# A change to a kernel

A Trainium2 kernel in raw Bass. Each change is traced through the code before it is run; then its result is given, and at the end why.

## The inputs

From the reference program:

~~~python
kernel_name = 'mk_decoder_preln_d4_seqx_r8_040d6f'
~~~

The reference program's inputs, by name, type and shape:

~~~text
x: float32 [8, 128, 128]
ctx_1024: float32 [8, 128, 128]
mask_BxS2_bf1: bool [8, 128]
L0_attn_ln_w: float32 [128]
L0_attn_ln_b: float32 [128]
L0_attn_W_in: float32 [128, 512]
L0_attn_conv_w: float32 [256, 1, 4]
L0_attn_conv_b: float32 [256]
L0_attn_W_xproj: float32 [256, 136]
L0_attn_W_dt: float32 [8, 256]
L0_attn_b_dt: float32 [256]
L0_attn_A_log: float32 [256, 64]
L0_attn_D: float32 [256]
L0_attn_W_out: float32 [256, 128]
L0_xattn_W_q: float32 [128, 128]
L0_xattn_W_kv: float32 [128, 256]
L0_xattn_W_c: float32 [128, 128]
L0_ffn_gate_weight: float32 [8, 128]
L0_ffn_w_gate: float32 [8, 64, 128]
L0_ffn_w_up: float32 [8, 64, 128]
L0_ffn_w_down: float32 [8, 128, 64]
L0_ffn_ws_gate: float32 [128, 128]
L0_ffn_ws_up: float32 [128, 128]
L0_ffn_ws_down: float32 [128, 128]
L1_attn_qkv_w: float32 [384, 128]
L1_attn_qkv_b: float32 [384]
L1_attn_proj_w: float32 [128, 128]
L1_attn_proj_b: float32 [128]
L1_attn_rel_pos_emb: float32 [255, 128]
L1_xattn_W: float32 [128, 256]
L1_xattn_b: float32 [128]
L1_ffn_Wg: float32 [128, 16]
L1_ffn_bg: float32 [16]
L1_ffn_bias: float32 [16]
L1_ffn_W1: float32 [16, 128, 256]
L1_ffn_b1: float32 [16, 256]
L1_ffn_W2: float32 [16, 256, 128]
L1_ffn_b2: float32 [16, 128]
L2_attn_wq: float32 [128, 128]
L2_attn_wk: float32 [128, 32]
L2_attn_wv: float32 [128, 32]
L2_attn_wo: float32 [128, 128]
L2_xattn_w_sim: float32 [384]
L2_xattn_b_sim: float32 [1]
L2_xattn_W_qv: float32 [512, 128]
L2_xattn_b_qv: float32 [128]
L2_ffn_ln1_w: float32 [128]
L2_ffn_ln1_b: float32 [128]
L2_ffn_ln2_w: float32 [128]
L2_ffn_ln2_b: float32 [128]
L2_ffn_Wqkv: float32 [128, 384]
L2_ffn_bqkv: float32 [384]
L2_ffn_Wo: float32 [128, 128]
L2_ffn_bo: float32 [128]
L2_ffn_gate_W: float32 [128, 8]
L2_ffn_fc1_w: float32 [8, 512, 128]
L2_ffn_fc1_b: float32 [8, 512]
L2_ffn_fc2_w: float32 [8, 128, 512]
L2_ffn_fc2_b: float32 [8, 128]
L3_attn_W_attn: float32 [128, 256]
L3_attn_b_attn: float32 [256]
L3_attn_W_k2: float32 [128, 128]
L3_attn_b_k2: float32 [128]
L3_attn_W_proj: float32 [128, 128]
L3_attn_b_proj: float32 [128]
L3_xattn_Wq: float32 [128, 128]
L3_xattn_bq: float32 [128]
L3_xattn_Wk: float32 [128, 128]
L3_xattn_bk: float32 [128]
L3_xattn_Wv: float32 [128, 128]
L3_xattn_bv: float32 [128]
L3_xattn_Wo: float32 [128, 128]
L3_xattn_bo: float32 [128]
L3_ffn_shared_up: float32 [512, 128]
L3_ffn_shared_gate: float32 [512, 128]
L3_ffn_shared_down: float32 [128, 512]
L3_ffn_routed_up: float32 [7, 512, 128]
L3_ffn_routed_gate: float32 [7, 512, 128]
L3_ffn_routed_down: float32 [7, 128, 512]
L3_ffn_router_w: float32 [7, 128]
~~~

## The kernel

This version passes the check below. Parts that the changes do not touch are left out, as marked.

~~~python
from contextlib import ExitStack
import numpy as np
import concourse.bass as bass
from concourse import mybir
F32 = mybir.dt.float32
BF16 = mybir.dt.bfloat16
U8 = mybir.dt.uint8
U32 = mybir.dt.uint32
I32 = mybir.dt.int32
ACT = mybir.ActivationFunctionType
ALU = mybir.AluOpType
AX = mybir.AxisListType
B, S, D = 8, 128, 128
T = B * S
HALF = 512
H, DH = 16, 8
HG = 4
# ... lines 18 to 22 left out
IC = INNER // 128
# ... lines 24 to 29 left out
        self.sem, self.n, self.i, self.k = sem, 0, None, 0
    def inc(self, instruction):
        instruction.then_inc(self.sem, 1)
        if self.i is None:
            self.n += 1
            return self.n
        self.k += 1
        return self.i * self.per + (self.n + self.k)
    def done(self, engine, instruction):
        engine.wait_ge(self.sem, self.inc(instruction))
# ... lines 40 to 47 left out
        self.sem, self.n, self.base = sem, 0, 0
# ... lines 49 to 54 left out
    def __init__(self, sem, depth, spare=0):
        self.sem, self.depth, self.spare = sem, depth, spare
# ... lines 57 to 93 left out
class Model:
    def __init__(self, nc, ctx, dram):
        self.nc, self.dram = nc, dram
        self.n_norm = self.n_attn = self.n_tail = self.n_moe = self.n_route = 0
        def sb(name, shape, dt=F32):
            return ctx.enter_context(nc.sbuf_tensor(name, shape, dt))
        def sem(name):
            return ctx.enter_context(nc.semaphore(name))
        self.X = sb("X", [S, B, D])
        self.XN = sb("XN", [S, B, D])
        self.XNT = sb("XNT", [D, T])
        self.CT = sb("CT", [D, T])
        self.CTOK = sb("CTOK", [S, B, D])
# ... lines 107 to 130 left out
        self.dve_steps, self.pool_steps = Steps(sem("dve_steps")), Steps(sem("pool_steps"))
# ... lines 132 to 137 left out
        self.proj, self.evac = sem("proj"), sem("evac")
        self.n_proj = self.n_evac = self.n_values = 0
# ... lines 140 to 151 left out
        self.sb, self.sem = sb, sem
# ... lines 153 to 160 left out
    def w(self, name, rows=slice(0, 128)):
        for table, pack in ((MAMBA_AT, self.mamba_pack), (SMALL_AT, self.small_pack)):
            if name in table:
                at, n = table[name]
                return pack[rows, at:at + n]
        raise KeyError(name)
    def row(self, name):
        at, n = ROWS_AT[name]
        return self.row_pack[:, at:at + n]
def bcast_mid(ap, n):
    return ap.unsqueeze(1).to_broadcast([ap.shape[0], n, ap.shape[1]])
def bcast_last(ap, n):
    return ap.unsqueeze(2).to_broadcast([ap.shape[0], ap.shape[1], n])
def keep_awake(nc, m, out, times):
    for _ in range(times):
        nc.tensor.matmul(out, m.identb[:], bcast_mid(m.identb[:], HG), start=True, stop=True)
# ... lines 177 to 180 left out
        def _(sp):
            sp.dma_start(m.X[:], d["x"]).then_inc(m.loaded_x, 16)
            sp.dma_start(m.mamba_pack[:], d["mamba"]).then_inc(m.loaded_mamba, 16)
            sp.dma_start(m.row_pack[:], d["rows"].to_broadcast([128, ROWS_N])).then_inc(m.loaded_rest, 16)
            sp.dma_start(m.CT[:], d["ctx_feat"]).then_inc(m.loaded_rest, 16)
            sp.dma_start(m.CTOK[:], d["ctx_tok"]).then_inc(m.loaded_rest, 16)
            sp.dma_start(m.rel[:], d["rel_pos"]).then_inc(m.loaded_rest, 16)
            sp.dma_start(m.mask8[:], d["mask"].to_broadcast([128, T])).then_inc(m.loaded_rest, 16)
        @block.gpsimd
        def _(pool):
            nc.gpsimd.memset(m.neghalf[:], -0.5)
        @block.tensor
        def _(pe):
            for ring in m.rings["tensor"]:
                pe.sem_inc(ring.sem, ring.start)
        @block.scalar
        def _(act):
            for ring in m.rings["scalar"]:
                act.sem_inc(ring.sem, ring.start)
        @block.vector
        def _(dve):
            for ring in m.rings["vector"]:
                dve.sem_inc(ring.sem, ring.start)
            m.dve_steps.inc(nc.vector.memset(m.q_mask[:], 0.0))
            m.dve_steps.done(dve, nc.vector.memset(m.k_mask[:], 0.0))
            nc.vector.memset(m.q_mask[32:33, :], 1.0)
            nc.vector.memset(m.k_mask[32:33, :], BIG)
            dve.wait_ge(m.loaded_x, 16)
            dve.wait_ge(m.loaded_mamba, 16)
            nc.vector.tensor_copy(m.identb[:], m.w("ident"))
def norm_stage(nc, m, src, dst, weight=None, bias=None):
    with ExitStack() as ctx:
        norm = Norm(nc, m, ctx, src, dst, weight, bias)
        norm.emit(ctx.enter_context(nc.Block()))
class Norm:
    def __init__(self, nc, m, ctx, src, dst, weight=None, bias=None, ps=None):
        n = m.n_norm
        m.n_norm += 1
        self.nc, self.m, self.n, self.src, self.dst, self.weight, self.bias = nc, m, n, src, dst, weight, bias
        self.stats = ctx.enter_context(nc.sbuf_tensor(f"stats{n}", [S, B, 6], F32))
        self.mv = ctx.enter_context(nc.sbuf_tensor(f"mv{n}", [S, B, 2], F32))
        self.ve = ctx.enter_context(nc.sbuf_tensor(f"ve{n}", [S, B], F32))
        self.rstd = ctx.enter_context(nc.sbuf_tensor(f"rstd{n}", [S, B], F32))
        self.ps = ps if ps is not None else ctx.enter_context(nc.psum_tensor(f"norm_ps{n}", [D, T], F32))
    def emit(self, block, complete=None):
        nc, m, n, src, dst, ps = self.nc, self.m, self.n, self.src, self.dst, self.ps
        stats, mv, ve, rstd, weight, bias = self.stats, self.mv, self.ve, self.rstd, self.weight, self.bias
        HB = B // 2
# ... lines 229 to 261 left out
        def _(pool):
            for half in range(2):
                bs = slice(half * HB, (half + 1) * HB)
                pool.wait_ge(m.stats_ready, 2 * n + half + 1)
                nc.gpsimd.tensor_tensor(rstd[:, bs], ve[:, bs], m.neghalf[:, bs], ALU.pow).then_inc(m.rstd_ready, 1)
        @block.tensor
        def _(pe):
            pe.wait_ge(m.stats_ready, 2 * n + 1)
            keep_awake(nc, m, ps[:, HALF:], 8)
            for b in range(B):
                pe.wait_ge(m.normed, n * B + b + 1)
                t = nc.tensor.transpose(ps[:, b * S:(b + 1) * S], dst[:, b, :], m.w("ident"))
                if b % 4 == 3:
                    t.then_inc(m.turned, 1)
                if b < 4:
                    keep_awake(nc, m, ps[:, HALF:], 1)
        @block.scalar
        def _(act):
            act.wait_ge(m.turned, 2 * n + 2)
            copy_turned(nc.scalar, 1)
def project(nc, m, jobs):
    with ExitStack() as ctx:
        ps = [ctx.enter_context(nc.psum_tensor(f"proj_ps{m.n_proj}_{i}", [128, HALF], F32)) for i in range(4)]
        block = ctx.enter_context(nc.Block())
        base_p, base_e = m.n_proj, m.n_evac
# ... lines 287 to 291 left out
        def _(pe):
            for u, (j, half) in enumerate(units):
                weights, sources = jobs[j][1:3]
                if u >= 4:
                    pe.wait_ge(m.evac, base_e + u - 3)
                for i, (w, s) in enumerate(zip(weights, sources)):
                    t = nc.tensor.matmul(ps[u % 4][0:w.shape[1], :], w, s[:, cols(half)], start=(i == 0),
                                         stop=(i == len(weights) - 1))
                t.then_inc(m.proj, 1)
# ... lines 301 to 331 left out
        self.bank = {(0, 0): PT[0], (1, 0): PT[1], (0, 1): PO, (1, 1): back, (2, 0): scores[2], (2, 1): scores[3]}
# ... lines 333 to 365 left out
    def add(self, pool, j, half):
        out = self.out(j, half).rearrange("p (b s) -> p b s", b=B // 2)
        pool.wait_ge(self.taken.sem, self.taken.at(self.at(j, half)))
        self.nc.gpsimd.tensor_tensor(out, out, self.swapped[j][half][:], ALU.add
                                     ).then_inc(self.ready.sem, self.ready.by(1))
# ... lines 371 to 377 left out
        self.nc.scalar.activation(self.out(j, half), self.flat(self.bank[j, half]), ACT.Identity, bias=self.parts[j][3]
                                  ).then_inc(self.ready.sem, self.ready.by(1))
# ... lines 380 to 407 left out
class Output:
    def __init__(self, nc, m, weight, bias_row=None, bias_times=1.0, target=None, norm=None):
        self.nc, self.m, self.weight, self.bias_row, self.bias_times = nc, m, weight, bias_row, bias_times
        self.Y = m.X if target is None else target
        self.norm = norm or (m.X, m.XN)
# ... lines 413 to 419 left out
        t = self.nc.tensor.transpose(self.turned_bank[b // 4][:, b % 4, :], self.m.O[:, b, :], self.m.w("ident"))
# ... lines 421 to 439 left out
    def add(self, dve, half):
        dve.wait_ge(self.projected.sem, self.projected.at(half + 1))
        if half == 0:
            dve.wait_ge(self.m.dve_steps.sem, self.m.dve_steps.n)
        bs = slice(4 * half, 4 * half + 4)
        return self.m.dve_steps.sem, self.m.dve_steps.inc(
            self.nc.vector.tensor_tensor(self.Y[:, bs, :], self.Y[:, bs, :], self.sum_bank[half], ALU.add))
def attend(nc, m, QT, KT, O, bias, beside=None, inputs=None, output=None, mixed=None):
# ... lines 448 to 451 left out
    with ExitStack() as ctx:
        sb = lambda name, shape, dt=F32: ctx.enter_context(nc.sbuf_tensor(f"{name}_a{call}", shape, dt))
        ps = lambda name, shape: ctx.enter_context(nc.psum_tensor(f"{name}{call}", shape, F32))
        KH = [sb(f"KH{i}", [D, HG, S]) for i in range(2)]
        shifted = [sb(f"shifted{i}", [S, HG, S]) for i in range(4)]
        PTs = [sb(f"PTs{i}", [S, HG, S]) for i in range(4)]
# ... lines 458 to 469 left out
        block = ctx.enter_context(nc.Block())
        ident = m.w("ident")
# ... lines 472 to 497 left out
        def _(pe):
# ... lines 499 to 526 left out
            def weigh(u):
# ... lines 528 to 608 left out
        def _(dve):
# ... lines 610 to 619 left out
            def normalise(b):
# ... lines 621 to 625 left out
                if mixed is not None:
                    m.dve_steps.done(dve, t)
                    P, weight = mixed
# ... lines 629 to 657 left out
        def _(act):
            def exp(u):
# ... lines 660 to 662 left out
                for j in range(HG):
                    t = nc.scalar.activation(shifted[u % 4][:, j, :], scores[u % 4][:, j, :], ACT.Exp, scale=-1.0,
                                             bias=nmax[:, u % 4, j:j + 1])
# ... lines 666 to 693 left out
def out_project(nc, m, O, weight, bias_row=None, bias_times=1.0, target=None, norm=None):
# ... lines 695 to 697 left out
    with ExitStack() as ctx:
        OT = ctx.enter_context(nc.sbuf_tensor(f"OT{n}", [D, T], F32))
        ps = ctx.enter_context(nc.psum_tensor(f"tail_t{n}", [D, T], F32))
        py = ctx.enter_context(nc.psum_tensor(f"tail_y{n}", [S, B, D], F32))
        norm = Norm(nc, m, ctx, *(norm or (m.X, m.XN)))
        block = ctx.enter_context(nc.Block())
        base_p, base_e = m.n_proj, m.n_evac
        m.n_proj += 4
        m.n_evac += 2
        halves = [slice(0, HALF), slice(HALF, T)]
        @block.tensor
        def _(pe):
            for b in range(B):
                t = nc.tensor.transpose(ps[:, b * S:(b + 1) * S], O[:, b, :], m.w("ident"))
                if b % 4 == 3:
                    t.then_inc(m.proj, 1)
            for b in range(B):
                if b % 4 == 0:
                    pe.wait_ge(m.evac, base_e + b // 4 + 1)
                t = nc.tensor.matmul(py[:, b, :], OT[:, b * S:(b + 1) * S], weight, start=True, stop=True)
                if b % 4 == 3:
                    t.then_inc(m.proj, 1)
        @block.scalar
        def _(act):
            for half in range(2):
                act.wait_ge(m.proj, base_p + half + 1)
                nc.scalar.activation(OT[:, halves[half]], ps[:, halves[half]], ACT.Copy).then_inc(m.evac, 1)
        @block.vector
        def _(dve):
            if bias_row is not None:
                m.dve_steps.done(dve, nc.vector.scalar_tensor_tensor(
                    out=Y[:], in0=bcast_mid(bias_row, B), scalar=bias_times, in1=Y[:], op0=ALU.mult, op1=ALU.add))
        def add(dve, half):
            dve.wait_ge(m.proj, base_p + 3 + half)
            bs = slice(4 * half, 4 * half + 4)
            return m.dve_steps.sem, m.dve_steps.inc(
                nc.vector.tensor_tensor(Y[:, bs, :], Y[:, bs, :], py[:, bs, :], ALU.add))
        norm.emit(block, add)
def add_products(nc, m, terms, bias_row=None):
    with ExitStack() as ctx:
        py = ctx.enter_context(nc.psum_tensor(f"sum_y{m.n_proj}", [S, B, D], F32))
        norm = Norm(nc, m, ctx, m.X, m.XN)
        block = ctx.enter_context(nc.Block())
# ... lines 741 to 743 left out
        def _(pe):
            for b in range(B):
                for k, (source, w) in enumerate(terms):
                    t = nc.tensor.matmul(py[:, b, :], source(b), w, start=(k == 0), stop=(k == len(terms) - 1))
                if b % 4 == 3:
                    t.then_inc(m.proj, 1)
        @block.vector
        def _(dve):
            if bias_row is not None:
                m.dve_steps.done(dve, nc.vector.tensor_tensor(m.X[:], m.X[:], bcast_mid(bias_row, B), ALU.add))
        def add(dve, half):
            dve.wait_ge(m.proj, base + half + 1)
            bs = slice(4 * half, 4 * half + 4)
            return m.dve_steps.sem, m.dve_steps.inc(
                nc.vector.tensor_tensor(m.X[:, bs, :], m.X[:, bs, :], py[:, bs, :], ALU.add))
# ... lines 759 to 763 left out
        sb = lambda name, shape, dt=F32: outer.enter_context(nc.sbuf_tensor(name, shape, dt))
# ... lines 765 to 793 left out
def mamba_inputs(nc, m, u, gate, delta, du, A, A_pairs, D_order, B2, C2, Cz, du_stored, spread):
    with ExitStack() as ctx:
        sb = lambda name, shape, dt=F32: ctx.enter_context(nc.sbuf_tensor(name, shape, dt))
        ps = lambda name, rows=128: ctx.enter_context(nc.psum_tensor(name, [rows, HALF], F32))
# ... lines 798 to 800 left out
        low, e, w, ln_w = (m.small_pack[:, k * IC * T:(k + 1) * IC * T].rearrange("p (c t) -> p c t", c=IC)
# ... lines 802 to 816 left out
        HB = B // 2
        halves = range(2)
        block = ctx.enter_context(nc.Block())
# ... lines 820 to 872 left out
        def _(act):
# ... lines 874 to 885 left out
            for h in halves:
# ... lines 887 to 894 left out
                for c in range(IC):
                    act.wait_ge(delta_done, h * IC + c + 1)
                    nc.scalar.activation(delta[:, c, cols[h]], Dp[c][:], ACT.Identity,
                                         bias=m.w("b_dt")[:, c:c + 1]).then_inc(delta_copied, 1)
# ... lines 899 to 950 left out
                nc.gpsimd.tensor_scalar(diagonal[:, k, :], m.w("ident"), conv_w[:, 1, k:k + 1], None, ALU.mult
                                        ).then_inc(diagonal_ready, 1)
# ... lines 953 to 960 left out
def scan_block(nc, m, u, gate, delta, du, A_pairs, D_order, B2, C2, Cz, du_stored, spread):
    UNITS, PER, DEEP = B * IC, 8, 3
    TURNS = [0, 10, 21, 32]
    TILES = UNITS * PER
    with ExitStack() as ctx:
        sb = lambda name, shape, dt=F32: ctx.enter_context(nc.sbuf_tensor(name, shape, dt))
# ... lines 967 to 971 left out
        decay = [ctx.enter_context(nc.psum_tensor(f"decay{k}", [128, 2, 4, S], F32)) for k in range(DEEP)]
        Y = ctx.enter_context(nc.psum_tensor("Y", [128, 4, 2, PAIRS], F32))
        py = decay[2][:].rearrange("p s i t -> p (s i) t")
        norm = Norm(nc, m, ctx, m.X, m.XN, ps=decay[0][:].rearrange("p s i t -> p (s i t)"))
# ... lines 976 to 990 left out
        block = ctx.enter_context(nc.Block())
# ... lines 992 to 1096 left out
                        t = nc.tensor.transpose(table_ps[:, c * 128:(c + 1) * 128], table[:, c, :], m.w("ident"))
# ... lines 1098 to 1123 left out
        def _(act):
# ... lines 1125 to 1145 left out
            for k in range(TILES + 11):
# ... lines 1147 to 1159 left out
                if k == TILES + 3:
                    act.wait_ge(scanned, free(2))
                    nc.scalar.activation(mask, m.mask8[:], ACT.Copy).then_inc(widened, 1)
# ... lines 1163 to 1169 left out
        def add(dve, half):
            if half == 1:
                gate_at(dve, IC - 1, B - 1, B)
            dve.wait_ge(m.proj, base + half + 1)
            bs = slice(4 * half, 4 * half + 4)
            return m.dve_steps.sem, m.dve_steps.inc(
                nc.vector.tensor_tensor(m.X[:, bs, :], m.X[:, bs, :], py[:, bs, :], ALU.add))
# ... lines 1177 to 1199 left out
        def _(pool):
            pool.wait_ge(m.loaded_small, 16)
class Route:
    def __init__(self, nc, m, ctx, E, weight, kind, comb, rows=(), onehot=None, ps=None):
# ... lines 1204 to 1208 left out
        sb = lambda name, shape, dt=F32: ctx.enter_context(nc.sbuf_tensor(f"{name}_r{n}", shape, dt))
        self.val, self.eq = sb("val", [S, B, EP]), sb("eq", [S, B, EP])
        self.best, self.index = sb("best", [S, B, 8]), sb("index", [S, B, 8], U32)
        self.indexf, self.wt, self.tmp = sb("indexf", [S, B, 2]), sb("wt", [S, B, 2]), sb("tmp", [S, B])
        self.ps = ps if ps is not None else ctx.enter_context(nc.psum_tensor(f"logits{n}", [S, B, EP], F32))
    def emit(self, block):
        nc, m, n, E, EP, kind, comb = self.nc, self.m, self.n, self.E, self.EP, self.kind, self.comb
        val, eq, best, index, indexf = self.val, self.eq, self.best, self.index, self.indexf
        wt, tmp, ps = self.wt, self.tmp, self.ps
# ... lines 1218 to 1279 left out
        def _(pe):
            for b in range(B):
                t = nc.tensor.matmul(ps[:, b, 0:E], m.XNT[:, b * S:(b + 1) * S], self.weight, start=True, stop=True)
            t.then_inc(m.logits_done, 1)
        @block.scalar
        def _(act):
# ... lines 1286 to 1288 left out
            elif kind == "softmax_all":
                act.wait_ge(m.dve_steps.sem, v["shifted"])
                t = nc.scalar.activation(val[:, :, 0:E], val[:, :, 0:E], ACT.Exp)
            else:
                act.wait_ge(m.dve_steps.sem, v["second"])
                t = nc.scalar.activation(tmp[:], tmp[:], ACT.Exp)
            t.then_inc(m.route_exped, 1)
def sparse_stage(nc, m, layer, routed, FC, kind, func, weights, source, rows=(), b2=None, gated=False, last=False,
                 residual=None, affine=None):
    E, EP = routed, 16 if routed > 8 else 8
# ... lines 1299 to 1302 left out
    F = FC * 128
# ... lines 1304 to 1312 left out
    with ExitStack() as ctx:
        sb = lambda name, shape, dt=F32: ctx.enter_context(nc.sbuf_tensor(f"{name}_s{call}", shape, dt))
        bank = lambda name: ctx.enter_context(nc.psum_tensor(f"{name}_s{call}", [128, HALF], F32))
        sem = lambda name: m.tally(name)
# ... lines 1317 to 1322 left out
        W = [space[:, i * WIDTH:(i + 1) * WIDTH] for space in dead for i in range(space.shape[1] // WIDTH)]
        W += [sb(f"W{i}", [128, WIDTH])[:] for i in range(2)]
        DEEP = len(W)
# ... lines 1326 to 1329 left out
        G = [bank(f"G{i}") for i in range(UPS)]
        turned_ps = [bank(f"turned{i}") for i in range(TURNS)]
        Y = [bank(f"Y{i}") for i in range(2)]
        if gated:
            U = [bank(f"U{i}") for i in range(2)]
# ... lines 1335 to 1343 left out
        norm = None if last else Norm(nc, m, ctx, m.X, m.XN)
# ... lines 1345 to 1357 left out
        steps = m.dve_steps
        rank = turned_ps[0]
        four = lambda t: t[:].rearrange("p (j d) -> p j d", j=4)
        halves = [slice(0, B // 2), slice(B // 2, B)]
        cols = lambda half: slice(half * HALF, (half + 1) * HALF)
        block = ctx.enter_context(nc.Block())
        if residual is not None:
            residual_added = sem("residual_added")
            @block.gpsimd
            def _(pool):
                nc.gpsimd.tensor_tensor(m.X[:], m.X[:], residual[:], ALU.add).then_inc(residual_added.sem, residual_added.by(1))
        route.emit(block)
        @block.sync
        def _(sp):
# ... lines 1372 to 1394 left out
            if last:
                for half in range(2):
                    sp.wait_ge(combined.sem, combined.at(half + 1))
                    sp.dma_start(m.dram["out"][:, halves[half], :], m.X[:, halves[half], :]).then_inc(m.stored, 16)
# ... lines 1399 to 1486 left out
                    t = nc.tensor.transpose(norm.ps[0:EP, b * S:(b + 1) * S], comb[:, b, :], m.w("ident"))
# ... lines 1488 to 1510 left out
        def _(act):
            for k in range(2):
                nc.scalar.activation(rows_out[:, k, :, 0:D], source[:], ACT.Copy).then_inc(copied_out.sem, copied_out.by(1))
# ... lines 1514 to 1520 left out
            else:
# ... lines 1522 to 1525 left out
                for j in range(NB):
# ... lines 1527 to 1529 left out
                    for fc in range(FC):
                        t = nc.scalar.activation(hid[j % HIDS][:, fc, :], G[j % UPS][:, fc * 128:(fc + 1) * 128], func,
                                                 bias=W[j % DEEP][:, down + F + fc:down + F + fc + 1])
                    t.then_inc(acted.sem, acted.by(1))
        @block.vector
        def _(dve):
# ... lines 1536 to 1562 left out
            def copy_turned(q):
# ... lines 1564 to 1573 left out
            def weigh(j):
                dve.wait_ge(downed.sem, downed.at(j + 1))
                nc.vector.tensor_scalar(xs[:, j, 0:D], Y[j % 2][:, 0:D], xs[:, j, D + 1:D + 2], None,
                                        ALU.mult).then_inc(y_weighed.sem, y_weighed.by(1))
# ... lines 1578 to 1609 left out
        def combine(dve, half):
# ... lines 1611 to 1613 left out
            nc.vector.tensor_tensor(x, x, back[:, 1, halves[half], :], ALU.add).then_inc(combined.sem, combined.by(1))
# ... lines 1615 to 1617 left out
            def _(dve):
                for half in range(2):
                    combine(dve, half)
        else:
            norm.emit(block, combine)
def ffn0_stage(nc, m):
# ... lines 1624 to 1627 left out
    with ExitStack() as ctx:
        sb = lambda name, shape, dt=F32: ctx.enter_context(nc.sbuf_tensor(f"{name}_f0", shape, dt))
# ... lines 1630 to 1634 left out
        with ExitStack() as inner:
            psum = lambda name: [inner.enter_context(nc.psum_tensor(f"{name}_f0_{i}", [128, HALF], F32))
                                 for i in range(2)]
            G, U, P = psum("G"), psum("U"), psum("P")
            route = Route(nc, m, inner, 8, m.w("L0f_router"), "sigmoid", comb[:])
            block = inner.enter_context(nc.Block())
            base_p, base_e = m.n_proj, m.n_evac
# ... lines 1642 to 1647 left out
            def _(pe):
                for u, (c, half) in enumerate(units):
                    if u >= 2:
                        pe.wait_ge(m.evac, base_e + u - 1)
                    for ps, w in ((G, wg), (U, wu)):
                        t = nc.tensor.matmul(ps[u % 2][:], w[:, at(c)], m.XNT[:, cols(half)], start=True, stop=True)
                    t.then_inc(m.proj, 1)
                    if u == 5:
                        pe.wait_ge(m.dve_steps.sem, route.comb_value)
# ... lines 1657 to 1668 left out
            def _(act):
                for u, (c, half) in enumerate(units):
                    act.wait_ge(m.proj, base_p + u + 1)
                    nc.scalar.activation(hid[:, c, cols(half)], G[u % 2][:], ACT.Silu)
                    nc.scalar.activation(up[:, c, cols(half)], U[u % 2][:], ACT.Copy).then_inc(m.evac, 1)
            @block.gpsimd
            def _(pool):
                for u, (c, half) in enumerate(units):
                    pool.wait_ge(m.evac, base_e + u + 1)
                    x = hid[:, c, cols(half)]
                    nc.gpsimd.tensor_tensor(x, x, up[:, c, cols(half)], ALU.mult).then_inc(hid_ready, 1)
            @block.vector
            def _(dve):
# ... lines 1682 to 1685 left out
                for half in range(2):
                    dve.wait_ge(m.comb_turned, k + half + 1)
                    nc.vector.tensor_copy(combT[0:8, cols(half)], P[half][0:8, :]).then_inc(m.comb_copied, 1)
                for u, (c, half) in enumerate(spreads):
# ... lines 1690 to 1692 left out
                    nc.vector.tensor_tensor(x, x, P[u % 2][:], ALU.mult).then_inc(spread_used, 1)
        add_products(nc, m, [((lambda b, c=c: hid[:, c, b * S:(b + 1) * S]), wd[:, at(c)]) for c in range(C)])
def cross_attention0(nc, m):
    m.V = m.sb("V", [S, B, H, 32])
    m.pos_parts = [m.sb(f"pos_part{k}", [S, H, S], BF16) for k in range(3)]
    with ExitStack() as ctx:
        sb = lambda name, shape, dt=F32: ctx.enter_context(nc.sbuf_tensor(f"{name}_x0", shape, dt))
        QT, KT = sb("QT", [D, T]), sb("KT", [D, T])
        four = lambda a: (lambda half: a[:, half * (B // 2):(half + 1) * (B // 2), :])
        inputs = Inputs(nc, m, [(QT, m.XNT, m.w("L0x_q"), m.w("L0x_qs")), (KT, m.CT, m.w("L0x_k"), m.w("L0x_ks"))],
                        m.CT, m.w("L0x_v"), turn=(four(m.masked_cos), four(m.masked_sin)), fresh=True)
        def hidden(g, b):
            at = slice(b * S, (b + 1) * S)
            return [(m.q_mask[0:64, at], bcast_mid(m.k_mask[0:64, at], HG))]
        def split_bias(pool, k):
            if k == 0:
                pool.wait_ge(m.bias_loaded, 16)
                m.pool_steps.done(pool, nc.gpsimd.tensor_tensor(m.pos_bias[:], bcast_mid(m.w("causal_flip"), H),
                                                                m.pos_bias[:], ALU.subtract))
            elif k < 4:
                part = m.pos_parts[k - 1]
                m.pool_steps.done(pool, nc.gpsimd.tensor_copy(part[:], m.pos_bias[:]))
                if k < 3:
                    m.pool_steps.done(pool, nc.gpsimd.tensor_tensor(m.pos_bias[:], m.pos_bias[:], part[:],
                                                                    ALU.subtract))
        attend(nc, m, QT, KT, m.O, bias=hidden, beside=split_bias, inputs=inputs, output=Output(nc, m, m.w("L0x_o")))
def attention1(nc, m):
    with ExitStack() as ctx:
        sb = lambda name, shape, dt=F32: ctx.enter_context(nc.sbuf_tensor(f"{name}_a1", shape, dt))
        QT, KT = sb("QT", [D, T]), sb("KT", [D, T])
        inputs = Inputs(nc, m, [(QT, m.XNT, m.w("L1a_q"), m.w("L1a_bq")), (KT, m.XNT, m.w("L1a_k"), m.w("L1a_bk"))],
                        m.XNT, m.w("L1a_v"), m.row("L1a_bv"))
        attend(nc, m, QT, KT, m.O,
               bias=lambda g, b: [(m.flipb[:], part[:, g * HG:(g + 1) * HG, :]) for part in m.pos_parts],
               inputs=inputs, output=Output(nc, m, m.w("L1a_o"), m.row("L1a_bo")))
def mix_stage1(nc, m):
    add_products(nc, m, [((lambda b: m.XNT[:, b * S:(b + 1) * S]), m.w("L1x_w1")),
                         ((lambda b: m.ctx_mean[:, b:b + 1].to_broadcast([D, S])), m.w("L1x_w2"))],
                 bias_row=m.row("L1x_b"))
def ffn1_stage(nc, m):
    sparse_stage(nc, m, "L1f", 16, 2, "softmax_two", ACT.Relu, m.dram["L1f_w"], m.XN,
                 rows=(m.row("L1f_bg"), m.row("L1f_bias")), b2=m.w("L1f_b2", slice(0, 16)))
def attention2(nc, m):
    with ExitStack() as ctx:
        sb = lambda name, shape, dt=F32: ctx.enter_context(nc.sbuf_tensor(f"{name}_a2", shape, dt))
        QT, KT = sb("QT", [D, T]), sb("KT", [D, T])
        inputs = Inputs(nc, m, [(QT, m.XNT, m.w("L2a_q"), m.w("L2a_qs")), (KT, m.XNT, m.w("L2a_k"), m.w("L2a_ks"))],
                        m.XNT, m.w("L2a_v"),
# ... lines 1741 to 1851 stand in the diff
        sb = lambda name, shape, dt=F32: ctx.enter_context(nc.sbuf_tensor(f"{name}_b2", shape, dt))
        QT, KT = sb("QT", [D, T]), sb("KT", [D, T])
        inputs = Inputs(nc, m, [(QT, m.XNT, m.w("L2f_q"), m.w("L2f_bq")), (KT, m.XNT, m.w("L2f_k"), m.w("L2f_bk"))],
                        m.XNT, m.w("L2f_v"), m.row("L2f_bv"))
        attend(nc, m, QT, KT, m.O, bias=m.causal, inputs=inputs,
               output=Output(nc, m, m.w("L2f_o"), m.row("L2f_bo"), target=m.XN,
                             norm=(m.XN, m.O, m.w("L2n2_w"), m.w("L2n2_b"))))
    sparse_stage(nc, m, "L2f", 8, 4, "softmax_two", ACT.Gelu, m.dram["L2f_w"], m.O,
                 b2=m.w("L2f_b2", slice(0, 8)), residual=m.XN, affine=(m.w("L2n2_w"), m.w("L2n2_b")))
def attention3(nc, m):
    with ExitStack() as ctx:
        sb = lambda name, shape, dt=F32: ctx.enter_context(nc.sbuf_tensor(f"{name}_a3", shape, dt))
        QT, KT, K2T = sb("QT", [D, T]), sb("KT", [D, T]), sb("K2T", [D, T])
        O2 = sb("O2", [S, B, D])
        inputs = Inputs(nc, m, [(QT, m.XNT, m.w("L3a_q"), m.w("L3a_bq")), (KT, m.XNT, m.w("L3a_k"), m.w("L3a_bk")),
                                (K2T, m.XNT, m.w("L3a_k2"), m.w("L3a_bk2"))])
        attend(nc, m, QT, KT, m.O, bias=m.causal, inputs=inputs)
        with ExitStack() as inner:
            later = inner.enter_context(nc.psum_tensor("later", [S, B, D], F32))
            base = m.n_proj
            m.n_proj += 1
            with nc.Block() as block:
                @block.tensor
                def _(pe):
                    for b in range(B):
                        t = nc.tensor.transpose(later[0:S - 1, b, :], m.XNT[:, b * S + 1:(b + 1) * S], m.w("ident"))
                    t.then_inc(m.proj, 1)
                @block.vector
                def _(dve):
                    dve.wait_ge(m.proj, base + 1)
                    v4 = lambda a: a.rearrange("p b (h d) -> p b h d", h=H)
                    for b in range(B):
                        heads = lambda a: a[0:S - 1, b, :].rearrange("p (h d) -> p h d", h=H)
                        nc.vector.tensor_tensor(m.V[0:S - 1, b, :, 0:DH], heads(later), heads(m.O), ALU.subtract)
        attend(nc, m, QT, K2T, O2, bias=m.strict, mixed=(m.O, m.w("row1")),
               output=Output(nc, m, m.w("L3a_o"), m.row("L3a_bo"), bias_times=2.0))
def autocorrelation3(nc, m):
    steps = m.dve_steps
    TOP = 4
    with ExitStack() as outer:
        sb = lambda name, shape, dt=F32: outer.enter_context(nc.sbuf_tensor(f"{name}_x3", shape, dt))
        fq, fq_swapped, fk, fv = (sb(name, [S, T]) for name in ("fq", "fq_swapped", "fk", "fv"))
        same, swapped = sb("same", [S, T]), sb("swapped", [S, T])
        sums, sums_swapped = sb("sums", [S, B * H]), sb("sums_swapped", [S, B * H])
        corr, best, index = sb("corr", [128, S]), sb("best", [128, 8]), sb("index", [128, 8], U32)
# ... lines 1897 to 1902 left out
        base_p, base_e = m.n_proj, m.n_evac
# ... lines 1904 to 1906 left out
        with nc.Block() as block:
            @block.vector
            def _(dve):
# ... lines 1910 to 1914 left out
                v["sums"] = steps.inc(nc.vector.tensor_reduce(sums[:], heads(same), AX.X, ALU.add))
                dve.wait_ge(steps.sem, v2)
                v["sums"] = steps.inc(nc.vector.tensor_reduce(sums_swapped[:], heads(swapped), AX.X, ALU.add))
                dve.wait_ge(m.proj, base_p + 1)
                steps.done(dve, nc.vector.tensor_copy(corr[:], pc[:]))
                steps.done(dve, nc.vector.max(best[:], corr[:]))
                v["shift"] = steps.inc(nc.vector.tensor_scalar(wt[:], best[:, 0:TOP], best[:, 0:1], None, ALU.subtract))
                steps.done(dve, nc.vector.max_index(index[:], best[:], corr[:]))
                steps.done(dve, nc.vector.tensor_copy(indexf[:], index[:, 0:TOP]))
                dve.wait_ge(m.evac, base_e + 1)
# ... lines 1925 to 1934 left out
                dve.wait_ge(m.proj, base_p + 2)
                v["wT"] = steps.inc(nc.vector.tensor_copy(wT[:], pw[:, 0:128]))
                dve.wait_ge(m.proj, base_p + 3)
# ... lines 1938 to 1940 left out
            def _(pe):
                pe.wait_ge(steps.sem, v["sums"])
                nc.tensor.matmul(pc[:], sums[:], m.w("corr_same"), start=True, stop=False)
                nc.tensor.matmul(pc[:], sums_swapped[:], m.w("corr_swapped"), start=False, stop=True).then_inc(m.proj, 1)
                pe.wait_ge(steps.sem, v["wvec"])
                nc.tensor.transpose(pw[:, 0:128], wvec[:], m.w("ident")).then_inc(m.proj, 1)
                pe.wait_ge(steps.sem, v["wT"])
                nc.tensor.matmul(pw[:, 128:256], m.w("dft"), wT[:], start=True, stop=True)
                nc.tensor.matmul(pw[:, 256:384], m.w("dft_swapped"), wT[:], start=True, stop=True).then_inc(m.proj, 1)
            @block.scalar
            def _(act):
                m.load_table(act, ACT.Exp)
                act.wait_ge(steps.sem, v["shift"])
                nc.scalar.activation(wt[:], wt[:], ACT.Exp).then_inc(m.evac, 2)
# ... lines 1955 to 1958 left out
def autocorrelation_inputs(nc, m, transforms):
    with ExitStack() as ctx:
        tok = [ctx.enter_context(nc.sbuf_tensor(f"tok{k}_x3", [S, B, D], F32)) for k in range(3)]
        pl = [ctx.enter_context(nc.psum_tensor(f"lin_ps{k}", [S, B, D], F32)) for k in range(2)]
        pt = [ctx.enter_context(nc.psum_tensor(f"dft_ps{k}", [S, HALF], F32)) for k in range(4)]
        lin_done, tok_ready = m.sem("lin_done"), m.sem("tok_ready")
        base_p, base_e = m.n_proj, m.n_evac
# ... lines 1966 to 1970 left out
        block = ctx.enter_context(nc.Block())
        @block.tensor
        def _(pe):
# ... lines 1974 to 1984 left out
            for u, (k, w, x, half) in enumerate(units):
# ... lines 1986 to 1988 left out
                if u >= 4:
                    pe.wait_ge(m.evac, base_e + u - 3)
                flat = tok[x][:].rearrange("p b d -> p (b d)")
                nc.tensor.matmul(pt[u % 4][:], m.w(w), flat[:, cols(half)], start=True, stop=True).then_inc(m.proj, 1)
        @block.vector
        def _(dve):
            for k in range(3):
                for half in range(2):
                    dve.wait_ge(lin_done, 2 * k + half + 1)
                    bs = slice(4 * half, 4 * half + 4)
                    nc.vector.tensor_tensor(tok[k][:, bs, :], pl[k % 2][:, bs, :],
                                            bcast_mid(m.row("L3x_b" + "qkv"[k]), B // 2), ALU.add).then_inc(tok_ready, 1)
        @block.scalar
        def _(act):
            for u, (k, w, x, half) in enumerate(units):
                act.wait_ge(m.proj, base_p + u + 1)
                nc.scalar.activation(transforms[k][:, cols(half)], pt[u % 4][:], ACT.Copy).then_inc(m.evac, 1)
def ffn3_stage(nc, m):
    sparse_stage(nc, m, "L3f", 7, 4, "softmax_all", ACT.Silu, m.dram["L3f_w"], m.XN, gated=True, last=True)
def build(nc, dram, stages):
    with ExitStack() as ctx:
# ... lines 2010 to 2014 left out
        with nc.Block() as block:
            @block.sync
            def _(sp):
                if stages < 3:
                    sp.wait_ge(m.bias_loaded, 16)
                if stages < N_STAGES:
                    for half in range(2):
                        bs = slice(half * (B // 2), (half + 1) * (B // 2))
                        sp.dma_start(dram["out"][:, bs, :], m.X[:, bs, :]).then_inc(m.stored, 16)
                sp.wait_ge(m.stored, 32)
# ... lines 2025 to 2027 left out
def pack(table, total, arrays, rows=128):
# ... lines 2029 to 2033 left out
def host_arrays(i):
# ... lines 2035 to 2040 left out
    row, at = 32 * g + 8 * q + 4 * j + r, 64 * j + 32 * (g // 2) + 8 * q + 4 * (g % 2) + r
# ... lines 2042 to 2084 left out
    both = np.where((f == 0) | (f == S // 2), 1.0, 2.0)[:, None] / S
# ... lines 2086 to 2092 left out
    halves = p // DH * DH + (d + DH // 2) % DH
# ... lines 2094 to 2175 left out
~~~

## The check

Each version is built for the chip and then run in the instruction-level simulator with its race detector on. The run must end, and the outputs must be finite and agree with the reference within bounds. A version can fail by a data race, a semaphore race, a deadlock, NaN or inf, wrong values, a read of memory that it has not written, or a refusal by the build. The simulator fills memory that was never written with NaN and refuses most reads of bytes that still belong to an earlier tile. The race detector takes semaphore waits and drains, with what follows from them, as order. Queue order serves between TensorE's matmuls and transposes, except in the row-tile case below; on another engine it does not order a compute instruction's write after an earlier compute instruction's read, whatever the distance. It also counts as data races, when nothing orders them, two engines on one PSUM bank and 32-partition quadrant, reads included; two matmuls from different row tiles of one tiling mode into one bank and quadrant; and two Pool instructions in which different Q7 cores both read or both write the same 16 partitions, the cores being counted from each operand's start partition. A wait on an engine's compute instruction covers its earlier compute instructions. Most reads of SBUF or PSUM bytes last written under another tensor's name are refused, padding included.

## Change 1, to the kernel above

~~~diff
--- before.py
+++ after.py
@@ -1741,111 +1741,139 @@
                         turn=[lambda half, t=t: bcast_mid(m.w(t), B // 2) for t in ("rope2c", "rope2s")])
         attend(nc, m, QT, KT, m.O, bias=m.causal, inputs=inputs, output=Output(nc, m, m.w("L2a_o")))
 def bidirectional2(nc, m):
-    with ExitStack() as outer:
-        sb = lambda name, shape, dt=F32: outer.enter_context(nc.sbuf_tensor(f"{name}_x2", shape, dt))
+    with ExitStack() as ctx:
+        sb = lambda name, shape, dt=F32: ctx.enter_context(nc.sbuf_tensor(f"{name}_x2", shape, dt))
+        ps = lambda name, shape: ctx.enter_context(nc.psum_tensor(f"{name}_x2", shape, F32))
         hw, P, PTs = sb("hw", [D, T]), sb("P", [S, B, S]), sb("PTs", [S, T])
         F2, F3, F4 = (sb(name, [D, T]) for name in ("F2", "F3", "F4"))
-        top, total, best = sb("top", [S, B]), sb("total", [S, B]), sb("best", [S, B])
+        top, low, total, best = sb("top", [S, B]), sb("low", [S, B]), sb("total", [S, B]), sb("best", [S, B])
         batt, btop, btotal = sb("batt", [B, S]), sb("btop", [B, 1]), sb("btotal", [B, 1])
         battT, hc = sb("battT", [S, B]), sb("hc", [D, B])
-        steps = m.dve_steps
+        sim, pt, hat, small = ps("sim", [S, B, S]), ps("pt", [S, T]), ps("hat", [D, T]), ps("small", [S, 512])
+        near, best_t, batt_t, ctx_t = small[:, 0:B], small[0:B, 128:256], small[:, 256:256 + B], small[:, 384:384 + B]
+        sums = sim
+        base_p, base_e = m.n_proj, m.n_evac
+        SIMILAR, NEAR, BEST_TURNED, P_TURNED, BATT_TURNED, HAT, CTX, SUMMED = (
+            (1, 2), 3, 4, (5, 7), 6, (8, 10), 9, (11, 12))
+        EXPED, BATT_EXPED, P_COPIED, BATT_COPIED, F2_READY = (1, 2), 3, (4, 6), 5, (7, 8)
+        m.n_proj += 12
+        m.n_evac += 8
+        v = {}
+        norm = Norm(nc, m, ctx, m.X, m.XN, ps=pt)
+        w, steps = m.w("L2x_wqv"), m.dve_steps
         halves = [slice(0, HALF), slice(HALF, T)]
-        with ExitStack() as ctx:
-            sim = ctx.enter_context(nc.psum_tensor("sim", [S, B, S], F32))
-            small = ctx.enter_context(nc.psum_tensor("small_x2", [S, 256], F32))
-            base_p, base_e = m.n_proj, m.n_evac
-            m.n_proj += 3
-            m.n_evac += 2
-            v = {}
-            with nc.Block() as block:
-                @block.vector
-                def _(dve):
-                    v["hw"] = steps.inc(nc.vector.tensor_scalar(hw[:], m.XNT[:], m.w("L2x_w3"), m.w("L2x_w2"),
-                                                                ALU.mult, ALU.add))
-                    dve.wait_ge(m.proj, base_p + 1)
-                    steps.done(dve, nc.vector.tensor_reduce(top[:], sim[:], AX.X, ALU.max))
-                    v["shift"] = steps.inc(nc.vector.tensor_tensor(P[:], sim[:], bcast_last(top[:], S), ALU.subtract))
-                    steps.done(dve, nc.vector.tensor_tensor(best[:], top[:], small[:, 0:B], ALU.add))
-                    v["best"] = steps.inc(nc.vector.tensor_scalar(best[:], best[:], m.row("L2x_bsim"), None, ALU.add))
-                    dve.wait_ge(m.proj, base_p + 2)
-                    steps.done(dve, nc.vector.tensor_reduce(btop[:], small[0:B, 128:256], AX.X, ALU.max))
-                    v["bshift"] = steps.inc(nc.vector.tensor_scalar(batt[:], small[0:B, 128:256], btop[:], None,
-                                                                    ALU.subtract))
-                    dve.wait_ge(m.evac, base_e + 2)
-                    steps.done(dve, nc.vector.tensor_reduce(total[:], P[:], AX.X, ALU.add))
-                    steps.done(dve, nc.vector.reciprocal(total[:], total[:]))
-                    steps.done(dve, nc.vector.tensor_tensor(P[:], P[:], bcast_last(total[:], S), ALU.mult))
-                    steps.done(dve, nc.vector.tensor_reduce(btotal[:], batt[:], AX.X, ALU.add))
-                    steps.done(dve, nc.vector.reciprocal(btotal[:], btotal[:]))
-                    nc.vector.tensor_scalar(batt[:], batt[:], btotal[:], None, ALU.mult)
-                @block.tensor
-                def _(pe):
-                    for b in range(B):
-                        nc.tensor.matmul(small[:, b:b + 1], m.XNT[:, b * S:(b + 1) * S], m.w("L2x_w1"),
+        batches = [slice(0, 4), slice(4, 8)]
+        by_batch = lambda x, half: x[:, halves[half]].rearrange("p (b s) -> p b s", b=4)
+        block = ctx.enter_context(nc.Block())
+        @block.vector
+        def _(dve):
+            for half in range(2):
+                v["hw", half] = steps.inc(nc.vector.tensor_scalar(
+                    hw[:, halves[half]], m.XNT[:, halves[half]], m.w("L2x_w3"), m.w("L2x_w2"), ALU.mult, ALU.add))
+            steps.done(dve, nc.vector.tensor_tensor(m.X[:], m.X[:], bcast_mid(m.row("L2x_b"), B), ALU.add))
+            for half, bs in enumerate(batches):
+                dve.wait_ge(m.proj, base_p + SIMILAR[half])
+                steps.done(dve, nc.vector.tensor_reduce(top[:, bs], sim[:, bs, :], AX.X, ALU.max))
+                v["low", half] = steps.inc(nc.vector.tensor_scalar(low[:, bs], top[:, bs], -1.0, None, ALU.mult))
+            dve.wait_ge(m.proj, base_p + NEAR)
+            steps.done(dve, nc.vector.tensor_tensor(best[:], top[:], near, ALU.add))
+            v["best"] = steps.inc(nc.vector.tensor_scalar(best[:], best[:], m.row("L2x_bsim"), None, ALU.add))
+            def even(half):
+                bs = batches[half]
+                dve.wait_ge(m.evac, base_e + EXPED[half])
+                steps.done(dve, nc.vector.tensor_reduce(total[:, bs], P[:, bs, :], AX.X, ALU.add))
+                steps.done(dve, nc.vector.reciprocal(total[:, bs], total[:, bs]))
+                v["P", half] = steps.inc(nc.vector.tensor_tensor(P[:, bs, :], P[:, bs, :],
+                                                                 bcast_last(total[:, bs], S), ALU.mult))
+            dve.wait_ge(m.proj, base_p + BEST_TURNED)
+            steps.done(dve, nc.vector.tensor_reduce(btop[:], best_t, AX.X, ALU.max))
+            v["batt_low"] = steps.inc(nc.vector.tensor_scalar(batt[:], best_t, btop[:], None, ALU.subtract))
+            even(0)
+            dve.wait_ge(m.evac, base_e + BATT_EXPED)
+            steps.done(dve, nc.vector.tensor_reduce(btotal[:], batt[:], AX.X, ALU.add))
+            steps.done(dve, nc.vector.reciprocal(btotal[:], btotal[:]))
+            v["batt"] = steps.inc(nc.vector.tensor_scalar(batt[:], batt[:], btotal[:], None, ALU.mult))
+            even(1)
+            dve.wait_ge(m.proj, base_p + CTX)
+            steps.done(dve, nc.vector.tensor_copy(hc[:], ctx_t))
+            for half, bs in enumerate(batches):
+                steps.inc(nc.vector.tensor_tensor(by_batch(F4, half), by_batch(m.XNT, half), bcast_last(hc[:, bs], S),
+                                                  ALU.mult))
+                dve.wait_ge(m.evac, base_e + F2_READY[half])
+                v["F", half] = steps.inc(nc.vector.tensor_tensor(F3[:, halves[half]], m.XNT[:, halves[half]],
+                                                                 F2[:, halves[half]], ALU.mult))
+        @block.tensor
+        def _(pe):
+            for b in range(B):
+                if b % 4 == 0:
+                    pe.wait_ge(steps.sem, v["hw", b // 4])
+                t = nc.tensor.matmul(sim[:, b, :], hw[:, b * S:(b + 1) * S], m.CT[:, b * S:(b + 1) * S],
+                                     start=True, stop=True)
+                if b % 4 == 3:
+                    t.then_inc(m.proj, 1)
+            for b in range(B):
+                t = nc.tensor.matmul(near[:, b:b + 1], m.XNT[:, b * S:(b + 1) * S], m.w("L2x_w1"),
+                                     start=True, stop=True)
+            t.then_inc(m.proj, 1)
+            pe.wait_ge(steps.sem, v["best"])
+            nc.tensor.transpose(best_t, best[:], m.w("ident")).then_inc(m.proj, 1)
+            keep_awake(nc, m, hat[:, halves[0]], 6)
+            def turn_rows(half):
+                pe.wait_ge(steps.sem, v["P", half])
+                for b in range(4 * half, 4 * half + 4):
+                    t = nc.tensor.transpose(pt[:, b * S:(b + 1) * S], P[:, b, :], m.w("ident"))
+                t.then_inc(m.proj, 1)
+            def weigh(half):
+                pe.wait_ge(m.evac, base_e + P_COPIED[half])
+                for b in range(4 * half, 4 * half + 4):
+                    t = nc.tensor.matmul(hat[:, b * S:(b + 1) * S], m.CTOK[:, b, :], PTs[:, b * S:(b + 1) * S],
                                          start=True, stop=True)
-                    pe.wait_ge(steps.sem, v["hw"])
-                    for b in range(B):
-                        t = nc.tensor.matmul(sim[:, b, :], hw[:, b * S:(b + 1) * S], m.CT[:, b * S:(b + 1) * S],
-                                             start=True, stop=True)
+                t.then_inc(m.proj, 1)
+            turn_rows(0)
+            pe.wait_ge(steps.sem, v["batt"])
+            nc.tensor.transpose(batt_t, batt[:], m.w("ident", slice(0, B))[:, 0:B]
+                                ).then_inc(m.proj, 1)
+            turn_rows(1)
+            weigh(0)
+            pe.wait_ge(m.evac, base_e + BATT_COPIED)
+            for b in range(B):
+                t = nc.tensor.matmul(ctx_t[:, b:b + 1], m.XN[:, b, :], battT[:, b:b + 1], start=True, stop=True)
+            t.then_inc(m.proj, 1)
+            weigh(1)
+            for b in range(B):
+                if b % 4 == 0:
+                    pe.wait_ge(steps.sem, v["F", b // 4])
+                for k, f in enumerate((m.XNT, F2, F3, F4)):
+                    t = nc.tensor.matmul(sums[:, b, :], f[:, b * S:(b + 1) * S], w[:, k * D:(k + 1) * D],
+                                         start=(k == 0), stop=(k == 3))
+                if b % 4 == 3:
                     t.then_inc(m.proj, 1)
-                    pe.wait_ge(steps.sem, v["best"])
-                    nc.tensor.transpose(small[0:B, 128:256], best[:], m.w("ident")).then_inc(m.proj, 2)
-                @block.scalar
-                def _(act):
-                    act.wait_ge(steps.sem, v["shift"])
-                    nc.scalar.activation(P[:], P[:], ACT.Exp).then_inc(m.evac, 1)
-                    act.wait_ge(steps.sem, v["bshift"])
-                    nc.scalar.activation(batt[:], batt[:], ACT.Exp).then_inc(m.evac, 1)
-        with ExitStack() as ctx:
-            pt = ctx.enter_context(nc.psum_tensor("pt_x2", [S, T], F32))
-            hat = ctx.enter_context(nc.psum_tensor("hat", [D, T], F32))
-            small = ctx.enter_context(nc.psum_tensor("small2", [S, 256], F32))
-            base_p, base_e = m.n_proj, m.n_evac
-            m.n_proj += 6
-            m.n_evac += 5
-            with nc.Block() as block:
-                @block.tensor
-                def _(pe):
-                    nc.tensor.transpose(small[:, 0:B], batt[:], m.w("ident", slice(0, B))[:, 0:B]).then_inc(m.proj, 1)
-                    for b in range(B):
-                        t = nc.tensor.transpose(pt[:, b * S:(b + 1) * S], P[:, b, :], m.w("ident"))
-                        if b % 4 == 3:
-                            t.then_inc(m.proj, 1)
-                    pe.wait_ge(m.evac, base_e + 1)
-                    for b in range(B):
-                        t = nc.tensor.matmul(small[:, 128 + b:129 + b], m.XN[:, b, :], battT[:, b:b + 1],
-                                             start=True, stop=True)
-                    t.then_inc(m.proj, 1)
-                    for b in range(B):
-                        if b % 4 == 0:
-                            pe.wait_ge(m.evac, base_e + 2 + b // 4)
-                        t = nc.tensor.matmul(hat[:, b * S:(b + 1) * S], m.CTOK[:, b, :], PTs[:, b * S:(b + 1) * S],
-                                             start=True, stop=True)
-                        if b % 4 == 3:
-                            t.then_inc(m.proj, 1)
-                @block.scalar
-                def _(act):
-                    act.wait_ge(m.proj, base_p + 1)
-                    nc.scalar.activation(battT[:], small[:, 0:B], ACT.Copy).then_inc(m.evac, 1)
-                    for half in range(2):
-                        act.wait_ge(m.proj, base_p + 2 + half)
-                        nc.scalar.activation(PTs[:, halves[half]], pt[:, halves[half]], ACT.Copy).then_inc(m.evac, 1)
-                    for half in range(2):
-                        act.wait_ge(m.proj, base_p + 5 + half)
-                        nc.scalar.activation(F2[:, halves[half]], hat[:, halves[half]], ACT.Copy).then_inc(m.evac, 1)
-                @block.vector
-                def _(dve):
-                    dve.wait_ge(m.proj, base_p + 4)
-                    steps.done(dve, nc.vector.tensor_copy(hc[:], small[:, 128:128 + B]))
-                    nc.vector.tensor_tensor(F4[:].rearrange("p (b s) -> p b s", b=B),
-                                            m.XNT[:].rearrange("p (b s) -> p b s", b=B), bcast_last(hc[:], S), ALU.mult)
-                    for half in range(2):
-                        dve.wait_ge(m.evac, base_e + 4 + half)
-                        nc.vector.tensor_tensor(F3[:, halves[half]], m.XNT[:, halves[half]], F2[:, halves[half]],
-                                                ALU.mult)
-        w = m.w("L2x_wqv")
-        add_products(nc, m, [((lambda b, f=f: f[:, b * S:(b + 1) * S]), w[:, k * D:(k + 1) * D])
-                             for k, f in enumerate((m.XNT, F2, F3, F4))], bias_row=m.row("L2x_b"))
+        @block.scalar
+        def _(act):
+            for half in range(2):
+                act.wait_ge(steps.sem, v["low", half])
+                for b in range(4 * half, 4 * half + 4):
+                    t = nc.scalar.activation(P[:, b, :], sim[:, b, :], ACT.Exp, bias=low[:, b:b + 1], scale=1.0)
+                t.then_inc(m.evac, 1)
+            act.wait_ge(steps.sem, v["batt_low"])
+            nc.scalar.activation(batt[:], batt[:], ACT.Exp).then_inc(m.evac, 1)
+            def copy_turned(half):
+                act.wait_ge(m.proj, base_p + P_TURNED[half])
+                nc.scalar.activation(PTs[:, halves[half]], pt[:, halves[half]], ACT.Copy
+                                     ).then_inc(m.evac, 1)
+            copy_turned(0)
+            act.wait_ge(m.proj, base_p + BATT_TURNED)
+            nc.scalar.activation(battT[:], batt_t, ACT.Copy).then_inc(m.evac, 1)
+            copy_turned(1)
+            for half in range(2):
+                act.wait_ge(m.proj, base_p + HAT[half])
+                nc.scalar.activation(F2[:, halves[half]], hat[:, halves[half]], ACT.Copy
+                                     ).then_inc(m.evac, 1)
+        def add(dve, half):
+            dve.wait_ge(m.proj, base_p + SUMMED[half])
+            bs = batches[half]
+            return steps.sem, steps.inc(nc.vector.tensor_tensor(m.X[:, bs, :], m.X[:, bs, :], sums[:, bs, :], ALU.add))
+        norm.emit(block, add)
 def block2(nc, m):
     norm_stage(nc, m, m.XN, m.O, m.w("L2n1_w"), m.w("L2n1_b"))
     with ExitStack() as ctx:
~~~

### Trace

1. The diff has one hunk, which rewrites `bidirectional2`.
- Two blocks and `add_products` become one block; three block boundaries go.
- New SBUF tile `low` [S, B]; the VectorE subtract into `P` becomes an Exp that reads `sim` with `bias=low`.
- PSUM: `sim`, `pt`, `hat` (4 KiB each) and `small` [S, 512] live together. `small` holds `near` (columns 0:8), `best_t` (partitions 0:8, columns 128:256), `batt_t` (256:264), `ctx_t` (384:392). `sums = sim`; `Norm` gets `ps=pt`.
- `m.proj` advances by 12, `m.evac` by 8; waits on `steps.sem` use `v`.

2. PSUM space. `sim`, `pt` and `hat` take 2 banks each; `small` is 512 × 4 = 2048 bytes, one bank. `Norm` allocates nothing in PSUM, since `ps=pt` is given. The total is 7 of 8 banks. All four views of `small` share one bank, and all touch quadrant 0.

3. Counts on `m.proj`, in TensorE order: `sim` halves 1, 2; `near` 3; `best_t` 4; `turn_rows(0)` 5; `batt_t` 6; `turn_rows(1)` 7; `weigh(0)` 8; `ctx_t` 9; `weigh(1)` 10; `sums` 11, 12. This matches SIMILAR (1, 2), NEAR 3, BEST_TURNED 4, P_TURNED (5, 7), BATT_TURNED 6, HAT (8, 10), CTX 9, SUMMED (11, 12). On `m.evac`, in ScalarE order: Exp halves 1, 2; `batt` Exp 3; `copy_turned(0)` 4; `battT` 5; `copy_turned(1)` 6; `F2` 7, 8. The constants agree. Each semaphore has one incrementing engine inside the block, and the vector function is traced first, so every `v` key exists when the others use it.

4. Can the waits form a cycle? With s the value of `steps.sem` at entry: `hw` s+1, s+2; `m.X` s+3; `top`/`low` s+4 to s+7; `best` s+8, s+9; `btop` s+10; `batt_low` s+11; `even(0)` s+12 to s+14; `batt` s+17; `even(1)` s+20; `hc` s+21; F4/F3 s+22 to s+25.
TensorE needs s+9 for proj 4, s+14 for proj 5, s+17 for proj 6, s+20 for proj 7. VectorE reaches s+11 after proj 4, s+14 after evac 1, s+17 after evac 3 (which needs s+11), s+20 after evac 2. Evac 4, 5, 6 need proj 5, 6, 7; proj 8, 9, 10 need evac 4, 5, 6; evac 7, 8 need proj 8, 10. Every wait points backwards along this chain, so it runs to the end.

5. The `sim` banks. Batches 0 to 3 fill the first bank (4 × 512 bytes), 4 to 7 the second. Can VectorE and ScalarE read one bank together? VectorE's `tensor_reduce(top[:, bs], sim[:, bs, :], ...)` is finished by `steps.done` before `low`, and ScalarE starts on that half after `act.wait_ge(steps.sem, v["low", half])`. While ScalarE reads the first bank, TensorE and VectorE can only be on the second. VectorE reads `sim` no more until `add`. The later `sums` writes follow `pe.wait_ge(m.evac, base_e + P_COPIED[half])`, which covers evac 1 and 2. `add(0)` reads the first bank at proj 11 while TensorE writes batches 4 to 7 in the second. The name stays `sim_x2`, so the alias closes.

6. The `small` bank, access by access. The Trainium skill, "PSUM — Partial Sum Buffer", states that two engines on one bank and quadrant collide even at disjoint columns.
- TensorE writes `near`; VectorE reads it after proj 3, at s+8.
- TensorE writes `best_t` after `v["best"]` = s+9, which covers that read.
- VectorE reads `best_t` after proj 4, at s+10 and s+11.
- TensorE writes `batt_t` after `v["batt"]` = s+17, which covers both.
- ScalarE reads `batt_t` after proj 6; that transpose follows s+17, so VectorE's reads are behind it too.
- TensorE writes `ctx_t` after `pe.wait_ge(m.evac, base_e + BATT_COPIED)`.
- VectorE copies `ctx_t` after proj 9, hence after ScalarE's read.
No two of these overlap. Each region is written by a single `start=True` matmul or a transpose before its read, so cleared bits do no harm.

7. `pt` and `hat`. `turn_rows(0)` writes the first `pt` bank, `copy_turned(0)` reads it after proj 5 while `turn_rows(1)` writes the second. `Norm` reuses `pt`: its `keep_awake(nc, m, ps[:, HALF:], 8)` follows TensorE's wait for evac 6, the last `pt` read. `keep_awake(nc, m, hat[:, halves[0]], 6)` writes 512 columns into the first `hat` bank; `weigh(0)` overwrites them later in TensorE order with `start=True`, and ScalarE reads only after proj 8. `weigh(1)` uses the other bank while that copy runs.

8. VectorE neighbours. `top` is finished before `low` and `best` read it. `best` is written at s+8 with `done`, rewritten in place at s+9, and read by TensorE after s+9. `btop`, `total` and `btotal` each pass through `done`. The two `even` calls touch disjoint slices. `batt`: VectorE write s+11, ScalarE Exp after `v["batt_low"]`, VectorE reduce after evac 3, scale after two `done`, TensorE after s+17. `P`: ScalarE writes, `even` waits EXPED, TensorE waits `v["P", half]`. `F4` has its own increment, and the wait on `v["F", half]` is for the later F3 instruction, which covers it. `F2` reaches TensorE through VectorE's wait on F2_READY. The bias add on `m.X` is finished at s+3, long before `add`.

9. `Norm` now shares the block with readers of `m.XN` and `m.XNT`. Does it overwrite them early? `m.XN` is read by the `ctx_t` matmuls (proj 9); VectorE has waited on proj 9 before any `Norm` work. `m.XNT` is read by F4/F3 (up to s+25) and by the `sums` matmuls (up to proj 12). ScalarE's `copy_turned(nc.scalar, 1)` waits `m.turned` 2n+2, raised by transposes behind all `sums` matmuls, which waited on s+25. The copy of half 0 and the VectorE part of `emit` lie in lines 229 to 261, left out. The first `m.turned` increment (b = 3) also comes after `sums` and the s+25 wait, so a copy gated on it is ordered.

10. Values and operands. The Exp computes exp(sim − top) with `low = -top`, a [128, 1] SBUF bias, the same form as `nmax[:, u % 4, j:j + 1]`; input PSUM and output SBUF are legal on ScalarE. `tensor_tensor(best[:], top[:], near, ...)` has one PSUM input. `by_batch` gives [128, 4, 128], matching `bcast_last(hc[:, bs], S)`. The four-term groups for `sums[:, b, :]` open and close one at a time per bank. The bias is added once, as before. `low` is written per half before ScalarE reads it.

11. The removed boundaries ordered `P`, `batt`, `F2`, `F3`, `F4` and the PSUM reuse; steps 5 to 9 found an explicit wait for each. The riskiest access is three engines sharing the `small` bank, the tightest pair being the `ctx_t` matmuls against ScalarE's read of `batt_t`, closed by `pe.wait_ge(m.evac, base_e + BATT_COPIED)`. The unseen part of `emit` is the remaining uncertainty. The version is expected to pass.

Verdict before the run: it passes the check (chance of passing: 85 in 100).

### Result

The version passed the check. It also gave the right result on a Trainium2 chip.

## Why change 1 passed

A near version failed with a data race:

~~~text
PsumBankConflict: PSUM bank conflict (core 0): DVE READ(hat_x2) and the earlier Activation READ(hat_x2) both use PSUM bank 4, partitions 0-31, and nothing orders them: the earlier instruction is Activation instruction #746 and engine DVE is only synchronized with Activation instructions through #744.
Prior Instruction I-11118 : ACT Activation wait:S[proj]>=24 out=[dt.float32@F2_x2_set:[[1024, 128], [1, 512]]] in=[dt.float32@hat_x2_set:[[1024, 128], [1, 512]], 0, 1, 0] func=ActivationFunctionType.Copy  update:S[evac]++1
[cut]
~~~

From that version to this one:

~~~diff
--- before.py
+++ after.py
@@ -1800,7 +1800,7 @@
                 steps.inc(nc.vector.tensor_tensor(by_batch(F4, half), by_batch(m.XNT, half), bcast_last(hc[:, bs], S),
                                                   ALU.mult))
-                dve.wait_ge(m.proj, base_p + HAT[half])
+                dve.wait_ge(m.evac, base_e + F2_READY[half])
                 v["F", half] = steps.inc(nc.vector.tensor_tensor(F3[:, halves[half]], m.XNT[:, halves[half]],
-                                                                 hat[:, halves[half]], ALU.mult))
+                                                                 F2[:, halves[half]], ALU.mult))
         @block.tensor
         def _(pe):
@@ -1843,5 +1843,4 @@
             for b in range(B):
                 if b % 4 == 0:
-                    pe.wait_ge(m.evac, base_e + F2_READY[b // 4])
                     pe.wait_ge(steps.sem, v["F", b // 4])
                 for k, f in enumerate((m.XNT, F2, F3, F4)):
~~~

The tightest place is the evacuation of `hat`. Each half of `hat` is 512 fp32 columns, one PSUM bank. In the near version two engines read that bank after the same `m.proj` count: ScalarE copied `hat[:, halves[half]]` into `F2`, and VectorE formed `F3` straight from `hat[:, halves[half]]` after `dve.wait_ge(m.proj, base_p + HAT[half])`. That wait orders VectorE behind the TensorE writes only, not behind ScalarE's copy. The message names this pair: `DVE READ(hat_x2)` and the earlier `Activation READ(hat_x2)`, I-11118, the Copy into `F2_x2_set`, on bank 4, partitions 0-31, with DVE synchronized only through #744 while the copy is #746.

The rule stands in the Trainium skill, "PSUM — Partial Sum Buffer": two engines on one bank and quadrant at once collide, a read against a read included, and the readers mostly get wrong data. The message agrees with it.

The passing version leaves ScalarE as the only reader of `hat`. VectorE waits `dve.wait_ge(m.evac, base_e + F2_READY[half])` (evac 7, 8) and multiplies by `F2[:, halves[half]]` in SBUF. The same wait makes TensorE's own wait on `F2_READY` unnecessary: `pe.wait_ge(steps.sem, v["F", b // 4])` is for the `F3` instruction, which follows the copy into `F2`. The near version on a chip: not run.

The trace in hindsight. One count was false: step 1 says that three block boundaries go, but three blocks becoming one removes two. The last sentence of step 6 holds per column only: `near` and `ctx_t` are each written by eight `start=True` matmuls, one per column. Neither point changes the verdict. Steps 6 to 8 decided it: step 6 ordered the accesses to the `small` bank, step 7 listed ScalarE as the reader of `hat` after proj 8, and step 8 passed `F2` to TensorE through VectorE's wait on F2_READY. The trace named the `small` bank as the riskiest place; the near version broke at `hat` instead, a pairing that the trace never put as a question. Step 9 rested partly on the left-out part of `emit`; the pass settles that doubt, as it does the `pt` reuse by `Norm`.

To carry over. When a change lets a second engine take a matmul result straight from PSUM, list every engine that reads that bank and quadrant: a shared wait on the producer does not order two readers. When a direct wait is dropped, confirm that a remaining wait still covers the same producer, on a later compute instruction of its engine or, as here, through another engine.
